# Filler matmuls on TensorE in the attention prologue and in the second layer's attention slots

A Trainium2 kernel in raw Bass, reviewed for correctness before it was run.

## The reference

~~~python
import numpy as np
import jax
import jax.numpy as jnp
def _softmax(x, axis=-1):
    return jax.nn.softmax(x, axis=axis)
def _gelu(x):
    return jax.nn.gelu(x, approximate=True)
def _silu(x):
    return jax.nn.silu(x)
def _sigmoid(x):
    return jax.nn.sigmoid(x)
def _layernorm(x, axis=-1, eps=1e-05):
    m = jnp.mean(x, axis=axis, keepdims=True)
    v = jnp.var(x, axis=axis, keepdims=True)
    return (x - m) / jnp.sqrt(v + eps)
def _scatter_add(tgt, idx, src, axis=0):
    return tgt.at[idx].add(src)
def _segment_sum(src, seg, n):
    return jax.ops.segment_sum(src, seg, n)
kernel_name = 'mk_seq_preln_d2_jaxref_r8_4b84d8'
def setup_inputs(seed: int=0):
    np.random.seed(seed)
    _w = jnp.asarray
    def _L0_attn_setup():
        import jax, jax.numpy as jnp
        import numpy as np
        B, S, D, H = (2, 256, 128, 16)
        DH = D // H
        key = jax.random.key(seed)
        ks = jax.random.split(key, 5)
        scale = 1.0 / np.sqrt(D)
        return {'in_features': jax.random.normal(ks[0], (B, S, D), jnp.float32), 'Wq': jax.random.normal(ks[1], (D, D), jnp.float32) * scale, 'Wk': jax.random.normal(ks[2], (D, D), jnp.float32) * scale, 'Wv': jax.random.normal(ks[3], (D, D), jnp.float32) * scale, 'Wo': jax.random.normal(ks[4], (D, D), jnp.float32) * scale}
    _L0_attn_in = _L0_attn_setup()
    def _L0_ffn_setup():
        import jax, jax.numpy as jnp
        import numpy as np
        NEG_INF = -1e+30
        def _moe_forward(x, router_w, router_b, w1, b1, w2, b2, top_k=2):
            B, S, D = x.shape
            E = router_w.shape[1]
            logits = jnp.einsum('bsd,de->bse', x, router_w) + router_b
            top_vals, top_idx = jax.lax.top_k(logits, top_k)
            keep = jax.nn.one_hot(top_idx, E, dtype=logits.dtype).sum(-2) > 0
            sparse_logits = jnp.where(keep, logits, NEG_INF)
            gating = jax.nn.softmax(sparse_logits, axis=-1)
            xf = x.reshape(-1, D)
            gf = gating.reshape(-1, E)
            h = jax.nn.relu(jnp.einsum('td,edh->eth', xf, w1) + b1[:, None, :])
            y = jnp.einsum('eth,ehd->etd', h, w2) + b2[:, None, :]
            out = jnp.einsum('etd,te->td', y, gf)
            return out.reshape(B, S, D)
        key = jax.random.key(seed)
        ks = jax.random.split(key, 5)
        B, S, D, E, H = (2, 256, 128, 8, 512)
        scale = 0.02
        return {'x': jax.random.normal(ks[0], (B, S, D), dtype=jnp.float32), 'router_w': jax.random.normal(ks[1], (D, E), dtype=jnp.float32) * scale, 'router_b': jnp.zeros((E,), dtype=jnp.float32), 'w1': jax.random.normal(ks[2], (E, D, H), dtype=jnp.float32) * scale, 'b1': jnp.zeros((E, H), dtype=jnp.float32), 'w2': jax.random.normal(ks[3], (E, H, D), dtype=jnp.float32) * scale, 'b2': jnp.zeros((E, D), dtype=jnp.float32)}
    _L0_ffn_in = _L0_ffn_setup()
    def _L1_attn_setup():
        import jax, jax.numpy as jnp
        import numpy as np
        import math
        B, N, E, D = (4, 1024, 128, 64)
        key = jax.random.key(seed)
        kx, kq, kk, kv, ko = jax.random.split(key, 5)
        x = jax.random.normal(kx, (B, N, E), dtype=jnp.float32)
        wq = jnp.sign(jax.random.normal(kq, (D, E), dtype=jnp.float32)) / math.sqrt(E)
        wk = jnp.sign(jax.random.normal(kk, (D, E), dtype=jnp.float32)) / math.sqrt(E)
        wv = jnp.sign(jax.random.normal(kv, (D, E), dtype=jnp.float32)) / math.sqrt(E)
        wo = jnp.sign(jax.random.normal(ko, (E, D), dtype=jnp.float32)) / math.sqrt(D)
        return {'x': x, 'wq': wq, 'wk': wk, 'wv': wv, 'wo': wo}
    _L1_attn_in = _L1_attn_setup()
    def _L1_ffn_setup():
        import jax, jax.numpy as jnp
        import numpy as np
        D_MODEL = 128
        MLP_DIM = 512
        N_EXPERTS = 8
        B, T = (4, 128)
        key = jax.random.key(seed)
        ks = jax.random.split(key, 7)
        scale_in = (1.0 / D_MODEL) ** 0.5
        scale_out = (1.0 / MLP_DIM) ** 0.5
        bound_g = (1.0 / D_MODEL) ** 0.5
        w_gate = jax.random.uniform(ks[0], (D_MODEL, N_EXPERTS), minval=-bound_g, maxval=bound_g, dtype=jnp.float32)
        b_gate = jax.random.uniform(ks[1], (N_EXPERTS,), minval=-bound_g, maxval=bound_g, dtype=jnp.float32)
        W1 = jax.random.uniform(ks[2], (N_EXPERTS, D_MODEL, MLP_DIM), minval=-scale_in, maxval=scale_in, dtype=jnp.float32)
        b1 = jnp.zeros((N_EXPERTS, MLP_DIM), dtype=jnp.float32)
        W2 = jax.random.uniform(ks[3], (N_EXPERTS, MLP_DIM, D_MODEL), minval=-scale_out, maxval=scale_out, dtype=jnp.float32)
        b2 = jnp.zeros((N_EXPERTS, D_MODEL), dtype=jnp.float32)
        x = jax.random.normal(ks[4], (B, T, D_MODEL), dtype=jnp.float32)
        return {'x': x, 'w_gate': w_gate, 'b_gate': b_gate, 'W1': W1, 'b1': b1, 'W2': W2, 'b2': b2}
    _L1_ffn_in = _L1_ffn_setup()
    _d = {'L0_attn_in_features': _L0_attn_in['in_features'], 'L0_attn_Wq': _L0_attn_in['Wq'], 'L0_attn_Wk': _L0_attn_in['Wk'], 'L0_attn_Wv': _L0_attn_in['Wv'], 'L0_attn_Wo': _L0_attn_in['Wo'], 'L0_ffn_router_w': _L0_ffn_in['router_w'], 'L0_ffn_router_b': _L0_ffn_in['router_b'], 'L0_ffn_w1': _L0_ffn_in['w1'], 'L0_ffn_b1': _L0_ffn_in['b1'], 'L0_ffn_w2': _L0_ffn_in['w2'], 'L0_ffn_b2': _L0_ffn_in['b2'], 'L1_attn_wq': _L1_attn_in['wq'], 'L1_attn_wk': _L1_attn_in['wk'], 'L1_attn_wv': _L1_attn_in['wv'], 'L1_attn_wo': _L1_attn_in['wo'], 'L1_ffn_w_gate': _L1_ffn_in['w_gate'], 'L1_ffn_b_gate': _L1_ffn_in['b_gate'], 'L1_ffn_W1': _L1_ffn_in['W1'], 'L1_ffn_b1': _L1_ffn_in['b1'], 'L1_ffn_W2': _L1_ffn_in['W2'], 'L1_ffn_b2': _L1_ffn_in['b2']}
    _x0 = _d['L0_attn_in_features']
    _d['L0_attn_in_features'] = jax.random.normal(jax.random.fold_in(jax.random.key(seed), 1), (16, 256, 128), dtype=_x0.dtype)
    del _x0
    return _d
def reference(L0_attn_in_features, L0_attn_Wq, L0_attn_Wk, L0_attn_Wv, L0_attn_Wo, L0_ffn_router_w, L0_ffn_router_b, L0_ffn_w1, L0_ffn_b1, L0_ffn_w2, L0_ffn_b2, L1_attn_wq, L1_attn_wk, L1_attn_wv, L1_attn_wo, L1_ffn_w_gate, L1_ffn_b_gate, L1_ffn_W1, L1_ffn_b1, L1_ffn_W2, L1_ffn_b2):
    def _L0_attn_ref(in_features, Wq, Wk, Wv, Wo):
        import jax, jax.numpy as jnp
        import numpy as np
        B, S, D, H = (2, 256, 128, 16)
        DH = D // H
        seq_len = in_features.shape[-2]
        q = in_features @ Wq.T
        k = in_features @ Wk.T
        v = in_features @ Wv.T
        def split(x):
            return jnp.moveaxis(x.reshape(*x.shape[:-1], H, DH), -3, -2)
        q, k, v = (split(q), split(k), split(v))
        scores = jnp.einsum('...hqd,...hkd->...hqk', q, k) / np.sqrt(DH)
        causal = jnp.triu(jnp.ones((seq_len, seq_len), bool), k=1)
        scores = jnp.where(causal, jnp.float32(-1000000000.0), scores)
        weights = jax.nn.softmax(scores, axis=-1)
        out = jnp.einsum('...hqk,...hkd->...hqd', weights, v)
        out = jnp.moveaxis(out, -3, -2).reshape(*in_features.shape[:-1], D)
        return out @ Wo.T
    def _L0_ffn_ref(x, router_w, router_b, w1, b1, w2, b2):
        import jax, jax.numpy as jnp
        import numpy as np
        NEG_INF = -1e+30
        def _moe_forward(x, router_w, router_b, w1, b1, w2, b2, top_k=2):
            B, S, D = x.shape
            E = router_w.shape[1]
            logits = jnp.einsum('bsd,de->bse', x, router_w) + router_b
            top_vals, top_idx = jax.lax.top_k(logits, top_k)
            keep = jax.nn.one_hot(top_idx, E, dtype=logits.dtype).sum(-2) > 0
            sparse_logits = jnp.where(keep, logits, NEG_INF)
            gating = jax.nn.softmax(sparse_logits, axis=-1)
            xf = x.reshape(-1, D)
            gf = gating.reshape(-1, E)
            h = jax.nn.relu(jnp.einsum('td,edh->eth', xf, w1) + b1[:, None, :])
            y = jnp.einsum('eth,ehd->etd', h, w2) + b2[:, None, :]
            out = jnp.einsum('etd,te->td', y, gf)
            return out.reshape(B, S, D)
        return _moe_forward(x, router_w, router_b, w1, b1, w2, b2, top_k=2)
    def _L1_attn_ref(x, wq, wk, wv, wo):
        import jax, jax.numpy as jnp
        import numpy as np
        import math
        B, N, E, D = (4, 1024, 128, 64)
        Q = jnp.einsum('bne,de->bnd', x, wq)
        K = jnp.einsum('bne,de->bnd', x, wk)
        V = jnp.einsum('bne,de->bnd', x, wv)
        energy = jnp.einsum('bnd,bne->bde', K, V)
        context = jnp.einsum('bnd,bde->bne', Q, energy)
        context = context * jnp.asarray(math.sqrt(3.0 / D), dtype=context.dtype)
        out = jnp.einsum('bnd,ed->bne', context, wo)
        return out
    def _L1_ffn_ref(x, w_gate, b_gate, W1, b1, W2, b2):
        import jax, jax.numpy as jnp
        import numpy as np
        D_MODEL = 128
        MLP_DIM = 512
        N_EXPERTS = 8
        B, T = (4, 128)
        b, t, d = x.shape
        x_flat = x.reshape(b * t, d)
        logits = x_flat @ w_gate + b_gate
        probs = jax.nn.softmax(logits, axis=-1)
        route_p = jnp.max(probs, axis=-1)
        route_idx = jnp.argmax(probs, axis=-1)
        h = jnp.einsum('nd,edm->enm', x_flat, W1) + b1[:, None, :]
        h = jax.nn.relu(h)
        y = jnp.einsum('enm,emd->end', h, W2) + b2[:, None, :]
        n = b * t
        out = y[route_idx, jnp.arange(n)] * route_p[:, None]
        return out.reshape(b, t, d)
    x = L0_attn_in_features
    x = x + _L0_attn_ref(_layernorm(x, axis=-1), L0_attn_Wq, L0_attn_Wk, L0_attn_Wv, L0_attn_Wo)
    x = x + _L0_ffn_ref(_layernorm(x, axis=-1), L0_ffn_router_w, L0_ffn_router_b, L0_ffn_w1, L0_ffn_b1, L0_ffn_w2, L0_ffn_b2)
    x = x + _L1_attn_ref(_layernorm(x, axis=-1), L1_attn_wq, L1_attn_wk, L1_attn_wv, L1_attn_wo)
    x = x + _L1_ffn_ref(_layernorm(x, axis=-1), L1_ffn_w_gate, L1_ffn_b_gate, L1_ffn_W1, L1_ffn_b1, L1_ffn_W2, L1_ffn_b2)
    return x
_drawn_inputs = setup_inputs
def setup_inputs(seed=0):
    import zlib
    import numpy as np
    out = dict(_drawn_inputs(seed))
    spreads = {'L0_ffn_router_b': (0.0, 0.1),
     'L0_ffn_b1': (0.0, 0.1),
     'L0_ffn_b2': (0.0, 0.1),
     'L1_ffn_b1': (0.0, 0.8),
     'L1_ffn_b2': (0.0, 2.0)}
    factors = {'L1_ffn_w_gate': 8.0, 'L1_ffn_b_gate': 8.0, 'L1_ffn_W1': 8.0, 'L1_ffn_W2': 8.0}
    for name, (base, spread) in spreads.items():
        noise = np.random.default_rng([zlib.crc32(name.encode()), seed]).standard_normal(out[name].shape)
        drawn = base * np.exp(spread * noise) if base else spread * noise
        out[name] = jnp.asarray(drawn.astype(out[name].dtype))
    for name, factor in factors.items():
        out[name] = (out[name] * factor).astype(out[name].dtype)
    return out
~~~

## The kernel before

This version passed the check below.

Parts that the change does not touch are left out, as marked.

~~~python
import concourse.bass as bass
from concourse import mybir
from concourse.alu_op_type import AluOpType as ALU
from contextlib import ExitStack
F32 = mybir.dt.float32
BF16 = mybir.dt.bfloat16
I32 = mybir.dt.int32
ACT = mybir.ActivationFunctionType
AX = mybir.AxisListType
P = 128
NSEQ, S, D = 16, 256, 128
TPS = S // P
NT = NSEQ * TPS
H, DH = 16, 8
NQ = H // 4
EPS = 1e-5
NPART = 3
E = 8
ROUTED = ((0, 6), (6, 8), (14, 8))
LATE = 22
HANDED = 4
YRING = 8
KS = NPART * NPART * DH
KM = KS + NPART
MASKED = -1e30
# ... lines 26 to 37 left out
def causal_attention(nc, t, dram, scratch):
    NU = 12
    NB = 4
    LEAD = 3
    EARLY = LEAD * TPS
    WR, LD = 1, NPART + NPART * NPART
    x, mean, rstd = t["x"], t["mean"], t["rstd"]
    with ExitStack() as ctx:
        def sb(name, shape, dt):
            return ctx.enter_context(nc.sbuf_tensor(name, shape, dt))
        def sem(name):
            return ctx.enter_context(nc.semaphore(name))
# ... lines 50 to 70 left out
        qst, kst, vaug = t["qst"], t["kst"], t["vaug"]
        ident, identb = t["ident"], t["identb"]
        max_ps = ctx.enter_context(nc.psum_tensor("max_ps", [P, 2, 512], F32))
        sc_ps = ctx.enter_context(nc.psum_tensor("sc_ps", [P, 3, 512], F32))
        av_ps = ctx.enter_context(nc.psum_tensor("av_ps", [P, 512], F32))
        mix_ps = ctx.enter_context(nc.psum_tensor("mix_ps", [P, 2, 512], F32))
# ... lines 77 to 134 left out
        def _(pe):
            def transpose_x(c, r, normed):
# ... lines 137 to 144 left out
                for s in range(TPS):
                    last = nc.tensor.transpose(mix_ps[:, bank_of(c), s * P:(s + 1) * P], xn[:, s, :], ident[:])
                last.then_inc(xnT_done, 1)
            def turn_rows(b, g, h, pair):
# ... lines 149 to 157 left out
                for k in range(2):
                    last = nc.tensor.transpose(mix_ps[:, bank, S + k * P:S + (k + 1) * P], rxr[:, i + k, 0, 0:D], ident[:])
                last.then_inc(r_xrT_done, 1)
            def turned(b):
# ... lines 162 to 171 left out
            def rank(g):
                J = 2 * ROUTED[g][1]
# ... lines 174 to 190 left out
                nc.tensor.matmul(mix_ps[:, bank_of(c), S:2 * S], t["wk0"][:], xnT[r][:], start=True, stop=True).then_inc(qk_done, 1)
            def project_v(c, r, normed, projected):
                if turned(c - 1):
                    pe.wait_ge(r_xrT_ready, turned(c - 1))
                pe.wait_ge(xnT_ready, c + 1)
                pe.wait_ge(resid_ready, projected)
                if counts(normed):
                    pe.wait_ge(on_ready, normed * 2)
                if isinstance(c, int) and c == 0:
                    pe.wait_ge(wvo_loaded, 32)
                for s in range(TPS):
                    last = nc.tensor.matmul(mix_ps[:, v_bank(c), s * P:(s + 1) * P], xnT[r][:, s * P:(s + 1) * P],
                                            t["wv0"][:], start=True, stop=True)
                last.then_inc(v_done, 1)
            def unit(c, r, k):
                if k == 0:
                    pe.wait_ge(stack_loaded[r], transfers(c, r, NB, LD))
                if k == 1 and counts(c):
                    pe.wait_ge(mT_ready, c)
                if counts(c * NU + k - 1):
                    pe.wait_ge(unit_reduced, c * NU + k - 1)
                s, h0, n = unit_heads(k)
                keys = P * (s + 1)
                bank = max_ps[:, (k + 1) % 2, :].rearrange("p (h k) -> p h k", k=keys)
                nc.tensor.matmul(bank[:, :, keys - P:keys], identb[:], t["mask_qk"][:, 0:n, :],
                                 start=True, stop=False, skip_group_check=True)
                for j in range(n):
                    last = nc.tensor.matmul(bank[:, j, :], qst[r][0:KS, h0 + j, s * P:(s + 1) * P],
                                            kst[r][0:KS, h0 + j, 0:keys], start=False, stop=True, skip_group_check=True)
                last.then_inc(unit_done, 1)
            def transpose_max(c):
                pe.wait_ge(mparts_ready, c + 1)
                out = max_ps[:, 0, :].bitcast(BF16)
                for s in range(TPS):
                    last = nc.tensor.transpose(out[:, s * P:(s + 1) * P], mpad[:, s, :], identb[:])
                last.then_inc(mT_done, 1)
            def scores(c, r, u):
                if u == 0:
                    pe.wait_ge(stack_loaded[r], transfers(c, r, NB, LD))
                    pe.wait_ge(mrows_loaded, (c + 1) * 16)
                    if c == 0:
                        pe.wait_ge(ones_loaded, 16 * NB)
                for bk in range(3):
                    keys = slice(0, P) if bk < 2 else slice(P, S)
                    if bk != 1 and counts(c * NQ + u):
                        pe.wait_ge(probs_ready, 2 * (c * NQ + u) - (bk == 0))
                    if bk < 2:
                        for n in range(2):
                            h = head_of(u, 2 * bk + n)
                            last = nc.tensor.matmul(sc_ps[:, bk, n * S:(n + 1) * S], kst[r][0:KM, h, keys],
                                                    qst[r][0:KM, h, :], start=True, stop=True)
                    else:
                        for n in range(4):
                            last = nc.tensor.matmul(sc_ps[:, 2, n * P:(n + 1) * P], kst[r][0:KM, head_of(u, n), keys],
                                                    qst[r][0:KM, head_of(u, n), P:S], start=True, stop=True)
                last.then_inc(scores_done, 1)
            def values(c, r, u):
                if u == 0:
                    pe.wait_ge(v_ready, 2 * (c + 1))
                pe.wait_ge(probs_causal, c * NQ + u + 1)
                if u == 0 and counts(c):
                    pe.wait_ge(oT_ready, c)
                col = (u // 2) * S
                for j in range(4):
                    nc.tensor.matmul(av_ps[32 * j:32 * j + 32, col:col + S], vaug[r % 2][:, 0, head_of(u, j), :], pT[u][:, j * S:(j + 1) * S],
                                     start=(u % 2 == 0), stop=False, tile_position=(0, 32 * j), skip_group_check=True)
                for j in range(4):
                    last = nc.tensor.matmul(av_ps[32 * j:32 * j + 32, col + P:col + S], vaug[r % 2][:, 1, head_of(u, j), :],
                                            pT[u][:, 4 * S + j * P:4 * S + (j + 1) * P], start=False, stop=(u % 2 == 1),
                                            tile_position=(0, 32 * j), skip_group_check=True)
                last.then_inc(av_done, 1)
            def transpose_o(c, r):
                pe.wait_ge(oT_ready, c + 1)
                if counts(c):
                    pe.wait_ge(x_added, c)
                pe.wait_ge(v_ready, t_v(c) * 2)
                for s in range(TPS):
                    for u in range(NQ // 2):
                        last = nc.tensor.transpose(mix_ps[:, s, u * P:(u + 1) * P], oT[r % 2][:, u, s * P:(s + 1) * P], ident[:])
                last.then_inc(o_done, 1)
            def t_v(c):
                return c + 2 if not isinstance(c, int) else min(c + 2, NSEQ)
            def transpose_on(c):
                pe.wait_ge(on_ready, 2 * (c + 1))
                for s in range(TPS):
                    last = nc.tensor.transpose(mix_ps[:, 0, s * P:(s + 1) * P], on[:, s, :], ident[:])
                last.then_inc(onT_done, 1)
            def project_out(c):
                if turned(c + 1):
                    pe.wait_ge(r_xrT_ready, turned(c + 1))
                pe.wait_ge(onT_ready, c + 1)
                for s in range(TPS):
                    last = nc.tensor.matmul(mix_ps[:, 0, S + s * P:S + (s + 1) * P], onT[:, s * P:(s + 1) * P],
                                            t["wo0"][:], start=True, stop=True)
                last.then_inc(out_done, 1)
            def prologue():
                transpose_x(0, 0, 0)
                transpose_x(1, 1, 0)
                project_qk(0, 0)
                project_qk(1, 1)
                transpose_x(2, 2, 0)
                project_qk(2, 2)
                project_v(0, 0, 0, 2)
                pe.wait_ge(ident_ready, 3)
                for k in range(NU):
                    unit(0, 0, k)
                transpose_max(0)
            def body(b, r, s1=True, s2=True, s4=True):
                before, after, later = (r - 1) % NB, (r + 1) % NB, (r + LEAD) % NB
                projected = b + LEAD + 1 if s1 else NSEQ
                g, at = stage(b)
                def next_units(*ks):
                    if s2:
                        for k in ks:
                            unit(b + 1, after, k)
                if s4:
                    values(b - 1, before, 3)
                    transpose_max(b)
                next_units(0, 1)
                if s4:
                    transpose_o(b - 1, before)
                next_units(2, 3)
                scores(b, r, 0)
                next_units(4)
                if at == "B":
                    turn_rows(b, g, 0, 0)
                if at == "C":
                    turn_rows(b, g, 1, 0)
                if s1:
                    transpose_x(b + LEAD, later, b)
                if at == "B":
                    turn_rows(b, g, 0, 1)
                if at == "C":
                    turn_rows(b, g, 1, 1)
                if s4:
                    transpose_on(b - 1)
                next_units(5)
                scores(b, r, 1)
                next_units(6)
                if s1:
                    project_qk(b + LEAD, later)
                next_units(7)
                scores(b, r, 2)
                values(b, r, 0)
                next_units(8)
                values(b, r, 1)
                scores(b, r, 3)
                next_units(9, 10)
                if s4:
                    project_out(b - 1)
                if at == "B":
                    logits(b, g, 0)
                if at == "C":
                    logits(b, g, 1)
                if at == "D":
                    rank(g)
                next_units(11)
                values(b, r, 2)
                if s2:
                    project_v(b + 1, after, b, projected)
            def tail(b, r):
                values(b, r, 3)
                transpose_o(b, r)
                transpose_on(b)
                project_out(b)
            run(pe, body, prologue, tail)
        @block.scalar
        def _(act):
            def copy_xT(c, r):
                act.wait_ge(xnT_done, c + 1)
                if counts(c - NB + 1):
                    act.wait_ge(v_done, c - NB + 1)
                if counts(c - NB + 1):
                    act.wait_ge(qk_done, c - NB + 1)
                nc.scalar.copy(xnT[r][:], mix_ps[:, bank_of(c), 0:S]).then_inc(xnT_ready, 1)
            def first_part(c, r):
                act.wait_ge(qk_done, c + 1)
                if counts(c - 1):
                    act.wait_ge(parts_stored[r % 2], transfers(c - 2, r % 2, 2, WR))
                nc.scalar.copy(parts[r % 2][:, :, 0, :], mix_ps[:, bank_of(c), :].rearrange("p (w s) -> p w s", w=2)).then_inc(part1_ready, 1)
            def copy_mT(c, r):
                act.wait_ge(mT_done, c + 1)
                if counts(c * 16):
                    act.wait_ge(mrows_loaded, c * 16)
                nc.scalar.copy(mT[:], max_ps[:, 0, :].bitcast(BF16)[0:NPART * H, 0:S]).then_inc(mT_ready, 1)
            def exp(c, u):
                act.wait_ge(scores_done, c * NQ + u + 1)
                if counts((c - 1) * NQ + u + 1):
                    act.wait_ge(av_done, (c - 1) * NQ + u + 1)
                nc.scalar.activation(pT[u][:, 0:4 * S], sc_ps[:, 0:2, :].rearrange("p a s -> p (a s)"), ACT.Exp,
                                     scale=float(DH) ** -0.5).then_inc(probs_ready, 1)
                nc.scalar.activation(pT[u][:, 4 * S:6 * S], sc_ps[:, 2, :], ACT.Exp, scale=float(DH) ** -0.5).then_inc(probs_ready, 1)
            def take_oT(c, r):
                act.wait_ge(av_done, NQ * (c + 1))
                nc.scalar.copy(oT[r % 2][:].rearrange("p u s -> p (u s)"), av_ps[:]).then_inc(oT_ready, 1)
            def copy_onT(c):
                act.wait_ge(onT_done, c + 1)
                if counts(c):
                    act.wait_ge(out_done, c)
                nc.scalar.copy(onT[:], mix_ps[:, 0, 0:S]).then_inc(onT_ready, 1)
            def route_deviations(g):
                first, n = ROUTED[g]
# ... lines 393 to 475 left out
        def _(dve):
# ... lines 477 to 618 left out
            def take_ranks(g):
                J = 2 * ROUTED[g][1]
# ... lines 621 to 625 left out
            def seat(g):
                first, n = ROUTED[g]
                J = 2 * n
# ... lines 629 to 731 left out
        def _(pool):
# ... lines 733 to 755 left out
            def prologue():
                nc.gpsimd.memset(ones_row[:], 1.0).then_inc(ones_ready, 1)
                nc.gpsimd.memset(ident[:], 0.0).then_inc(blank, 1)
                nc.gpsimd.memset(identb[:], 0.0).then_inc(blank, 1)
                nc.gpsimd.memset(t["mask_qk"][:], 0.0).then_inc(blank, 1)
                pool.wait_ge(blank, 3)
                for name in ("ident", "identb"):
                    nc.gpsimd.affine_select(out=t[name][:], in_=t[name][:], compare_op=ALU.not_equal, fill=1.0,
                                            base=0, pattern=[[-1, P]], channel_multiplier=1).then_inc(ident_ready, 1)
# ... lines 765 to 837 left out
FF = 512
FC = FF // P
CAP = NT * P
RT = P
NTHR = CAP // RT
REGION = CAP + RT
PK = 2 * FF + FC
NOWHERE = 1 << 20
def n_tiles(slots):
    return 2 * (((slots * NT * P - E) // RT + E + 1) // 2)
NCST = E + NTHR + n_tiles(2) + E + E + 1
FIRST_SEQS = LATE // TPS
PHASES = ((0, 10), (10, 18), (18, 36))
SECOND = ((0, 7), (7, 20))
NI1, NI2 = n_tiles(2) // 2, n_tiles(1) // 2
NIT = NI1 + NI2
NFIRST = 26
XRING = 6
# ... lines 856 to 942 left out
DL = 64
SCALED = ((0, 2), (2, 2), (4, 3), (7, 4), (11, 2), (13, 3))
LATER = ((0, 8), (8, 8), (16, 6), (22, 6), (28, 4))
PIECES = ((0, 2), (2, 2), (4, 4), (8, 4), (12, 4), (16, 6), (22, 4), (26, 6))
FIRST_PIECES = 6
# ... lines 948 to 951 left out
def experts(nc, t, dram, ys):
    GT = NT - LATE
    J = 2 * GT
    CUTS = ((0, 4), (4, 4), (8, GT - 8))
    W0, W1, WL = D + 1, 2 * (D + 1), D + E
    SLOT, RING = 32, YRING
    SLOTS = NSEQ + 4
    ts = slice(LATE, NT)
    pads, tidx, ident, wpack = t["pads"], t["tidx"], t["ident"], t["wpack0"]
    queue = (t["queue0"], t["queue1"])
    x, mean, rstd, stats, ntmp, top, filled, cst = (t[n] for n in ("x", "mean", "rstd", "stats", "ntmp", "top", "filled", "cst"))
# ... lines 963 to 966 left out
    with ExitStack() as ctx:
        def sb(name, shape, dt=F32):
            return ctx.enter_context(nc.sbuf_tensor(f"{name}_e", shape, dt))
        def ring(name, shape, n=2, dt=F32):
            return [sb(f"{name}{i}", shape, dt) for i in range(n)]
        def ps(name, shape):
            return ctx.enter_context(nc.psum_tensor(f"{name}_e", shape, F32))
        def sem(name):
            return ctx.enter_context(nc.semaphore(f"{name}_e"))
        xt, xT, hT, yt = ring("xt", [P, 2, W1], XRING), ring("xT", [P, 2 * RT]), ring("hT", [P, 2, FC, RT]), ring("yt", [P, 2, D], RING)
        wb = ring("wb", [P, 2, PK + D], 4)
        go = ring("go", [P, 2], RING, I32)
        back = sb("back", [P, 2, LATE, D])
# ... lines 980 to 990 left out
        pick, place, posf = sb("pick", [P, 9, E], BF16), sb("place", [P, 8, E]), sb("posf", [P, 8])
        h_ps = [ps(f"h_ps{i}", [P, 2, 512]) for i in range(2)]
        xT_ps, l_ps = ps("xT_ps", [P, 512]), ps("l_ps", [P, 512])
        y_ps = [ps(f"y_ps{i}", [P, 512]) for i in range(2)]
        ranks1 = l_ps[:, 0:(J + 1) * E].rearrange("p (j e) -> p j e", e=E)
        x_ps, g_ps, t1_ps = h_ps[1][:, 0, 0:S], h_ps[1][:, 0, S:S + D], h_ps[1][:, 0, S + D:S + 2 * D]
        m_ps = h_ps[1][:, 1, 0:WL]
        o_ps = l_ps[:, 0:TPS * (WL + E)].rearrange("p (s d) -> p s d", s=TPS)
        xt_loaded = [sem(f"xt_loaded{i}") for i in range(XRING)]
# ... lines 1000 to 1025 left out
        def ranks_of(g):
            bank = y_ps[0] if g < 3 else h_ps[1][:, 1, 256:512]
            return bank[:, 0:(LATER[g][1] + 1) * E].rearrange("p (j e) -> p j e", e=E)
        def root_closed(at):
# ... lines 1030 to 1163 left out
        def _(dve):
# ... lines 1165 to 1177 left out
            def copy_w(i, es):
                if i >= 4:
                    dve.wait_ge(y_ready, i - 3)
                for s in range(2):
                    nc.vector.tensor_copy(wb[i % 4][:, s, :], wpack[:, bass.ds(es[s], 1), :].rearrange("p a f -> p (a f)")).then_inc(w_ready, 1)
            def take_y(i):
                dve.wait_ge(y_done, i + 1)
                if i >= RING:
                    dve.wait_ge(y_stored[i % RING], stores(i, i % RING))
                sums = nc.vector.tensor_tensor(yt[i % RING][:], y_ps[i % 2][:, 0:2 * RT].rearrange("p (s d) -> p s d", d=D), wb[i % 4][:, :, PK:PK + D], ALU.add)
                if not layer(i):
                    sums.then_inc(y_ready, 1)
# ... lines 1190 to 1345 left out
            def first_work(i):
# ... lines 1347 to 1366 left out
                if i == 12:
                    nc.vector.tensor_scalar(centre[:], ident[:], -1.0 / D, None, ALU.add).then_inc(centre_ready, 1)
                    nc.vector.memset(pick[:], 0.0)
                    link(nc.vector.tensor_copy(filled[:], region))
# ... lines 1371 to 1429 left out
        def _(act):
# ... lines 1431 to 1435 left out
            def relu(i):
# ... lines 1437 to 1439 left out
                for s in range(2):
                    act.wait_ge(h_done, i * 2 + s + 1)
                    for c in range(FC):
                        last = nc.scalar.activation(hT[i % 2][:, s, c, :], h_ps[h_bank(i)][:, s, c * RT:(c + 1) * RT],
                                                    ACT.Relu, bias=wb[i % 4][:, s, FF + c:FF + c + 1])
                    last.then_inc(hT_ready, 1)
            def take_rows(h):
# ... lines 1447 to 1563 left out
        def _(pe):
            def transpose_in(i):
# ... lines 1566 to 1568 left out
                for s in range(2):
                    last = nc.tensor.transpose(xT_ps[:, s * P:(s + 1) * P], xt[i % XRING][:, s, 0:D], ident[:])
                last.then_inc(xT_done, 1)
            def hidden(i):
# ... lines 1573 to 1575 left out
                for s in range(2):
                    pe.wait_ge(w_ready, i * 2 + s + 1)
                    if i >= NFIRST:
                        pe.wait_ge(hT_ready, (i - 1) * 2 + s + 1)
                    for c in range(FC):
                        last = nc.tensor.matmul(h_ps[h_bank(i)][:, s, c * RT:(c + 1) * RT], wb[i % 4][:, s, c * P:(c + 1) * P],
                                                xT[i % 2][:, s * RT:(s + 1) * RT], start=True, stop=True)
                    last.then_inc(h_done, 1)
            def second(i):
                if i >= 2:
                    pe.wait_ge(y_ready, i - 1)
                if i == NI1:
                    pe.wait_ge(seated, 3)
                for s in range(2):
                    pe.wait_ge(hT_ready, i * 2 + s + 1)
                    for c in range(FC):
                        last = nc.tensor.matmul(y_ps[i % 2][:, s * D:(s + 1) * D], hT[i % 2][:, s, c, :],
                                                wb[i % 4][:, s, FF + FC + c * D:FF + FC + (c + 1) * D], start=(c == 0), stop=(c == FC - 1))
                last.then_inc(y_done, 1)
            def turn_rows(h):
                first, n = CUTS[h]
                pe.wait_ge(xr1_ready, first + n)
                if h:
                    pe.wait_ge(xrT_ready, h)
                for k in range(n):
                    last = nc.tensor.transpose(l_ps[:, k * P:(k + 1) * P], rxr[:, LATE + first + k, 0, 0:D], ident[:])
                last.then_inc(xrT_done, 1)
            def logits():
                pe.wait_ge(xrT_ready, len(CUTS))
                for h, (first, n) in enumerate(CUTS):
                    for k in range(n):
                        last = nc.tensor.matmul(l_ps[:, (first + k) * E:(first + k + 1) * E], xrT[h][:, k * P:(k + 1) * P], t["wr0"][:],
                                                start=True, stop=True)
                last.then_inc(lg1_done, 1)
            def rank_late():
                pe.wait_ge(picked1, 1)
                nc.tensor.matmul(ranks1.rearrange("p j e -> p (j e)"), t["before"][:], pick1[:].rearrange("p j e -> p (j e)"),
                                 start=True, stop=False, skip_group_check=True)
                for j in range(J):
                    last = nc.tensor.matmul(ranks1[:, j + 1:J + 1, :], t["onesb"][:],
                                            pick1[:, j:j + 1, :].to_broadcast([P, J - j, E]), start=False, stop=(j == J - 1),
                                            skip_group_check=True)
                last.then_inc(ranked1, 1)
            def products():
                pe.wait_ge(seated1, 2)
                pe.wait_ge(centre_ready, 1)
                nc.tensor.matmul(l_ps[:, 0:D], t["wkv1"][:, 0:D], t["wq1"][:], start=True, stop=True)
                nc.tensor.matmul(l_ps[:, D:2 * D], t["wkv1"][:, D:2 * D], t["wo1"][:], start=True, stop=True)
                nc.tensor.matmul(l_ps[:, 2 * D:3 * D], t["wo1"][:], t["wkv1"][:, D:2 * D], start=True, stop=True)
                nc.tensor.matmul(l_ps[:, 3 * D:3 * D + E], centre[:], t["wr1"][:], start=True, stop=True).then_inc(ab_done, 1)
            def router():
                pe.wait_ge(ab_ready, 1)
                nc.tensor.matmul(l_ps[:, 3 * D + E:3 * D + 2 * E], BT[:], wrc[:], start=True, stop=True).then_inc(ab_done, 1)
            def turn(i):
                pe.wait_ge(xn_ready, i + 1)
                if i:
                    pe.wait_ge(t1_ready, i)
                else:
                    pe.wait_ge(hT_ready, 2 * NFIRST)
                for s in range(TPS):
                    nc.tensor.transpose(x_ps[:, s * P:(s + 1) * P], xn[i % 2][:, s, :], ident[:])
                for s in range(TPS):
                    last = nc.tensor.matmul(g_ps, xn[i % 2][:, s, :], xn[i % 2][:, s, :], start=(s == 0), stop=(s == TPS - 1))
                last.then_inc(g_done, 1)
            def first_product(i):
                pe.wait_ge(xg_ready, i + 1)
                nc.tensor.matmul(t1_ps, g_sb[i % 2][:], AT[:], start=True, stop=True).then_inc(t1_done, 1)
            def second_product(i):
                pe.wait_ge(t1_ready, i + 1)
                if i:
                    pe.wait_ge(m_ready, i)
                else:
                    pe.wait_ge(ab_ready, 2)
                nc.tensor.matmul(m_ps, t1[i % 2][:], B[:], start=True, stop=True).then_inc(m_done, 1)
            def outputs(i):
                pe.wait_ge(m_ready, i + 1)
                if i:
                    pe.wait_ge(x_added, i)
                for s in range(TPS):
                    last = nc.tensor.matmul(o_ps[:, s, :], xnT[i % 2][:, s * P:(s + 1) * P], m_sb[i % 2][:], start=True, stop=True)
                last.then_inc(o_done, 1)
            def rank(g):
                n = LATER[g][1]
                pe.wait_ge(picked, g + 1)
                if g:
                    pe.wait_ge(seated, g)
                else:
                    pe.wait_ge(y_ready, NI1)
                out = ranks_of(g)
                nc.tensor.matmul(out.rearrange("p j e -> p (j e)"), t["before"][:], pick[:, 0:n + 1, :].rearrange("p j e -> p (j e)"),
                                 start=True, stop=False, skip_group_check=True)
                for j in range(n):
                    last = nc.tensor.matmul(out[:, j + 1:n + 1, :], t["onesb"][:], pick[:, j:j + 1, :].to_broadcast([P, n - j, E]),
                                            start=False, stop=(j == n - 1), skip_group_check=True)
                last.then_inc(ranked, 1)
            def slot_begin(i):
                if i < NSEQ:
                    turn(i)
                if 0 <= i - 1 < NSEQ:
                    second_product(i - 1)
            def slot_end(i):
                if i < NSEQ:
                    first_product(i)
                if 0 <= i - 1 < NSEQ:
                    outputs(i - 1)
                for g in choices(i - 1):
                    rank(g)
            transpose_in(0)
            for i in range(NI1 + 1):
                if i == 0:
                    hidden(0)
                if i + 1 < NI1:
                    transpose_in(i + 1)
                if 0 < i < NI1:
                    hidden(i)
                if i == 4:
                    rank_late()
                if i >= SLOT:
                    slot_begin(i - SLOT)
                if 0 <= i - 1 < NI1:
                    second(i - 1)
                if i >= SLOT:
                    slot_end(i - SLOT)
                if i == 0:
                    turn_rows(0)
                    turn_rows(1)
                if i == 1:
                    turn_rows(2)
                if i == 2:
                    logits()
                if i == 14:
                    products()
                if i == 16:
                    router()
            for i in range(NI1 + 1 - SLOT, SLOTS - 3):
                slot_begin(i)
                slot_end(i)
            transpose_in(NI1)
            for i in range(NI1, NIT + 1):
                if i == NI1:
                    hidden(NI1)
                if i + 1 < NIT:
                    transpose_in(i + 1)
                if NI1 < i < NIT:
                    hidden(i)
                if NI1 <= i - 1:
                    second(i - 1)
                if i < NI1 + 3:
                    slot_begin(SLOTS - 3 + i - NI1)
                    slot_end(SLOTS - 3 + i - NI1)
def program(nc, dram):
    ys = nc.dram_tensor("expert_rows", (2 * NT * P, D), F32).ap()
    scratch = [nc.dram_tensor(f"parts_scratch{i}", (2, NPART, DH, H, S), BF16).ap() for i in range(2)]
    with ExitStack() as ctx:
        t = {"queue0": nc.dram_tensor("expert_queues0", (E * REGION, D + 1), F32).ap(), "queue1": nc.dram_tensor("expert_queues1", (E * REGION, 2 * (D + 1)), F32).ap(), "packs_loaded": ctx.enter_context(nc.semaphore("packs_loaded")), "scattered": ctx.enter_context(nc.semaphore("scattered"))}
        for name in ("scattered_b", "scattered_c", "scattered1", "scattered_d", "tabled"):
            t[name] = ctx.enter_context(nc.semaphore(name))
        t["tails_stored"] = ctx.enter_context(nc.semaphore("tails_stored"))
        t["y_stored"] = [ctx.enter_context(nc.semaphore(f"y_stored{i}")) for i in range(YRING)]
        t["loaded"] = [ctx.enter_context(nc.semaphore(f"loaded{i}")) for i in range(8)]
        def alloc(c, *named):
            for name, shape, dt in named:
                t[name] = c.enter_context(nc.sbuf_tensor(name, shape, dt))
        alloc(ctx, ("x", [P, NT, D], F32), ("stats", [P, NT, 6], F32), ("mean", [P, NT], F32), ("rstd", [P, NT], F32),
              ("ntmp", [P, 5, NT], F32), ("eps", [P, 1], F32), ("ident", [P, P], F32), ("identb", [P, P], BF16),
              ("wr0", [D, E], F32), ("br0", [P, E], F32), ("wr1", [D, E], F32), ("br1", [P, E], F32),
              ("cst", [P, NCST], F32), ("ids", [P, NT, 2], I32), ("tri", [P, 2 * P], F32), ("before", [P, P], BF16), ("onesb", [P, P], BF16),
              ("wq1", [DL, D], F32), ("wkv1", [DL, 2 * D], F32), ("wo1", [DL, D], F32),
              ("gates", [P, 2, NT], F32), ("pads", [P, 2 * NIT], I32), ("tidx", [P, 2, 2 * NIT], I32), ("tails", [P, E], I32), ("nothing", [P, 2 * (D + 1)], F32),
              ("rxr", [P, NT, 2, D + 1], F32), ("rseats", [P, 2, NT], mybir.dt.uint32), ("top", [P, 2, NT], F32), ("filled", [P, E], F32), ("wpack0", [P, E, PK + D], F32))
        t["tables"] = [ctx.enter_context(nc.sbuf_tensor(f"tiles{n}", [P] + shape, F32)) for n, shape in enumerate(
            ([E, NTHR], [2 * E], [2 * E], [NI1, 2 * E], [NI1, 2 * E], *([NI1],) * 5, [2 * E], [E + 1]))]
        with ExitStack() as c1:
            alloc(c1, ("wq0", [D, D], F32), ("wk0", [D, D], F32), ("wv0", [D, D], F32), ("wo0", [D, D], F32),
                  ("mask_qk", [P, 4, P], BF16))
            shared = t["wpack0"][:].rearrange("p e f -> p (e f)").bitcast(BF16)
            for k, name in enumerate(("qst", "kst")):
                t[name] = [shared[:, (2 * k + i) * H * S:(2 * k + i + 1) * H * S].rearrange("p (h s) -> p h s", s=S) for i in range(2)]
                t[name] += [c1.enter_context(nc.sbuf_tensor(f"{name}{i}", [P, H, S], BF16)) for i in range(2, 4)]
            t["vaug"] = [c1.enter_context(nc.sbuf_tensor(f"vaug{i}", [P, TPS, H, 32], F32)) for i in range(2)]
            causal_attention(nc, t, dram, scratch)
        experts(nc, t, dram, ys)
def kernel(**inputs):
    import numpy as _np
    import concourse.bacc as _bacc
    from concourse.bass_utils import run_bass_kernel_spmd as _run
    def lay(a):
        return _np.ascontiguousarray(a)
    def by_feature(w):
        return lay(w.reshape(H, DH, D).transpose(2, 1, 0).reshape(D, D))
    def pack(w1, b1, w2):
        w1, b1, w2 = (_np.asarray(a) for a in (w1, b1, w2))
        parts = [w1, b1.reshape(E, FC, P).transpose(0, 2, 1), w2.reshape(E, FC, P, D).transpose(0, 2, 1, 3).reshape(E, P, FF)]
        return lay(_np.concatenate(parts, axis=2).transpose(1, 0, 2))
    nc = _bacc.Bacc("TRN2", target_bir_lowering=False, num_devices=1)
    i = {k: _np.asarray(v) for k, v in inputs.items()}
    x = i["L0_attn_in_features"]
    ntl = n_tiles(2)
    shape_constants = _np.concatenate([_np.broadcast_to(v, (P, len(v))) for v in (
        E - _np.arange(E), RT * _np.arange(NTHR), _np.arange(ntl), REGION * _np.arange(E), _np.arange(E))]
        + [_np.arange(P)[:, None]], axis=1)
    arrays = {
        "x": lay(x.reshape(NT * P, D)),
        "wq0": by_feature(i["L0_attn_Wq"]), "wk0": by_feature(i["L0_attn_Wk"]),
        "wv0": lay(i["L0_attn_Wv"].T), "wo0": lay(i["L0_attn_Wo"].T),
        "wr0": lay(i["L0_ffn_router_w"]), "br0": lay(i["L0_ffn_router_b"].reshape(1, E)),
        "wr1": lay(i["L1_ffn_w_gate"]), "br1": lay(i["L1_ffn_b_gate"].reshape(1, E)),
        "wq1": lay(i["L1_attn_wq"]), "wkv1": lay(_np.concatenate([i["L1_attn_wk"], i["L1_attn_wv"]], axis=1)),
        "wo1": lay(i["L1_attn_wo"].T),
        "b2r0": lay(i["L0_ffn_b2"]), "b2r1": lay(i["L1_ffn_b2"]),
        "wpack0": pack(i["L0_ffn_w1"], i["L0_ffn_b1"], i["L0_ffn_w2"]),
        "wpack1": pack(i["L1_ffn_W1"], i["L1_ffn_b1"], i["L1_ffn_W2"]),
        "cst": lay(shape_constants.astype(_np.float32)),
        "ids": lay(_np.arange(2)[None, None, :] * (NT * P) + _np.arange(NT)[None, :, None] * P + _np.arange(P)[:, None, None]).astype(_np.int32),
        "tri": lay(_np.concatenate([_np.triu(_np.ones((P, P), _np.float32), 1), _np.ones((P, P), _np.float32)], axis=1)),
    }
    dram = {k: nc.dram_tensor(f"in_{k}", a.shape, mybir.dt.from_np(a.dtype), kind="ExternalInput").ap() for k, a in arrays.items()}
    dram["out"] = nc.dram_tensor("out_x", (NT * P, D), F32, kind="ExternalOutput").ap()
    program(nc, dram)
    r = _run(nc, [{f"in_{k}": a for k, a in arrays.items()}], core_ids=[0])
    return r.results[0]["out_x"].reshape(x.shape)
~~~

## The change

The change keeps the TensorE clock gate open during stretches where the engine mostly waits for others. In the first phase's prologue it issues identity-by-identity products into `av_ps` after each score unit and before `transpose_max(0)`. In the expert phase it issues one filler after `slot_begin` and two after `slot_end` for the slots that run between the two expert layers, multiplying `ident` by an idle weight buffer into the idle `h_ps[0]` bank. Nothing reads the filler results, and no semaphore is added.

~~~diff
--- before.py
+++ after.py
@@ -282,8 +282,11 @@
                 for s in range(TPS):
                     last = nc.tensor.matmul(mix_ps[:, 0, S + s * P:S + (s + 1) * P], onT[:, s * P:(s + 1) * P],
                                             t["wo0"][:], start=True, stop=True)
                 last.then_inc(out_done, 1)
+            def keep_awake(n):
+                for _ in range(n):
+                    nc.tensor.matmul(av_ps[:, 0:P], ident[:], ident[:], start=True, stop=True)
             def prologue():
                 transpose_x(0, 0, 0)
                 transpose_x(1, 1, 0)
                 project_qk(0, 0)
@@ -293,8 +296,10 @@
                 project_v(0, 0, 0, 2)
                 pe.wait_ge(ident_ready, 3)
                 for k in range(NU):
                     unit(0, 0, k)
+                    keep_awake(1)
+                keep_awake(3)
                 transpose_max(0)
             def body(b, r, s1=True, s2=True, s4=True):
                 before, after, later = (r - 1) % NB, (r + 1) % NB, (r + LEAD) % NB
                 projected = b + LEAD + 1 if s1 else NSEQ
@@ -1667,18 +1672,23 @@
                 for j in range(n):
                     last = nc.tensor.matmul(out[:, j + 1:n + 1, :], t["onesb"][:], pick[:, j:j + 1, :].to_broadcast([P, n - j, E]),
                                             start=False, stop=(j == n - 1), skip_group_check=True)
                 last.then_inc(ranked, 1)
-            def slot_begin(i):
+            def keep_awake(n):
+                for _ in range(n):
+                    nc.tensor.matmul(h_ps[0][:, 0, 0:S], ident[:], wb[0][:, 0, 0:S], start=True, stop=True)
+            def slot_begin(i, awake=0):
                 if i < NSEQ:
                     turn(i)
                 if 0 <= i - 1 < NSEQ:
                     second_product(i - 1)
-            def slot_end(i):
+                keep_awake(awake)
+            def slot_end(i, awake=0):
                 if i < NSEQ:
                     first_product(i)
                 if 0 <= i - 1 < NSEQ:
                     outputs(i - 1)
+                keep_awake(awake)
                 for g in choices(i - 1):
                     rank(g)
             transpose_in(0)
             for i in range(NI1 + 1):
@@ -1707,10 +1717,10 @@
                     products()
                 if i == 16:
                     router()
             for i in range(NI1 + 1 - SLOT, SLOTS - 3):
-                slot_begin(i)
-                slot_end(i)
+                slot_begin(i, 1)
+                slot_end(i, 2)
             transpose_in(NI1)
             for i in range(NI1, NIT + 1):
                 if i == NI1:
                     hidden(NI1)
~~~

## The check

The check is the build for the chip, then a run in the instruction-level simulator with its race detector on. The run must end, and the outputs must be finite and agree with the reference within bounds. The ways it can end:

A. it passes
B. a data race: two accesses to the same memory (SBUF, PSUM or DRAM) that nothing orders, a PSUM bank conflict among them
C. a semaphore race: a wait that different increments can meet, or an increment or clear that is not ordered with a wait and can change what the wait sees
D. deadlock or hang: instructions wait on each other for ever, whether the build finds the cycle, the simulator stops, or the run times out
E. NaN or inf turns up in an output or on the way
F. wrong values: finite, but they differ from the reference by more than the check allows
G. a read of memory that was never written or still holds another tile's data, or an access out of bounds
H. the build refuses the kernel: no space, an operand or instruction that the hardware rules do not allow, or a check of the builder such as low-precision accumulation
I. the chip stops the program with an error

## The review, before the run

The Trainium skill's TensorE page says the array clock falls to half rate after an idle window of about 3.4 µs. The purpose is therefore sound. The fillers carry no wait and no increment, so only their operands and outputs need ordering.

**Prologue, `av_ps[:, 0:P]`.** The next writer is `values(0, 0, 0)`, later in the same TensorE stream. The reader is `take_oT`, behind `av_done`. `values` opens each half with `start=(u % 2 == 0)` in all four quadrants, so the bits the fillers set are cleared and their data is overwritten. No accumulation group is open in that bank during the prologue. The open groups of `unit` are in `max_ps`, another bank. Safe.

**Prologue, `ident`.** `pe.wait_ge(ident_ready, 3)` stands before the loop, and `ident` is fully written by then. Operands and output are fp32, 128 columns. Safe.

**Expert phase, `h_ps[0][:, 0, 0:S]`.** The sizes are `NI1 = 36`, `NI2 = 20`, `SLOTS = 20`, so the changed loop is `range(5, 17)`, or 12 slots and 36 fillers. Before slot 5 the stream has issued `second(35)`, which waits `hT_ready >= 72`, so `relu(35)` has left the bank. The attention scratch `x_ps`, `g_ps`, `t1_ps`, `m_ps` lies in `h_ps[1]`; `o_ps` is in `l_ps`; the ranks use `y_ps[0]` or `h_ps[1]`. `hidden(36)` overwrites with `start=True` in TensorE order. No bank conflict is visible.

**Expert phase, `wb[0][:, 0, 0:S]`.** This is a new read of a live ring buffer. Its last contents come from `copy_w(32)`, whose `w_ready` count was already awaited by `hidden(32)`. The data is therefore written and finite.

The next writer is `copy_w(36)`, since 36 % 4 = 0. Its visible guard is `dve.wait_ge(y_ready, i - 3)`, that is `y_ready >= 33`. That covers `second(32)`, the last TensorE reader before this change, and is met long before slot 5 ends. It says nothing about fillers issued in slots 5 to 16.

VectorE can legitimately want that copy early. `SECOND = ((0, 7), (7, 20))` releases 14 tiles first. After 22 token tiles, 22·128 − 8·127 = 1800 rows guarantee 14 full tiles, so their experts are known once group 2 is seated. `pe.wait_ge(seated, 3)` in `second(NI1)` agrees with this.

The last fillers follow `outputs(15)` in slot 16, after its `o_done` increment. A VectorE wait on `o_done >= 16` does not cover them. Only a later TensorE increment would: a `ranked` from slot 16, or `xT_done` from `transpose_in(36)`. `hidden(36)` needs `w_ready >= 73` immediately afterwards, so the natural place for `copy_w(36)` is ahead of a wait on either. The VectorE order is in omitted lines, so this is not proved.

If unordered, a filler's read and VectorE's write of `wb[0]` form a race. The product is thrown away, so the numbers would still be right; the race detector would object.

**Other checks.** `ident` is not rewritten in the expert phase by any code shown. The moving operand has 256 fp32 columns and the output fits one 2 KiB bank. The `keep_awake` names are local to different blocks. Slots 17 to 19 keep `awake=0`. No semaphore count changes, so deadlock is unlikely. The `wb[0]` bytes read are weights, so NaN is unlikely.

**Least trusted place:** the read of `wb[0]` in the second `keep_awake` against `copy_w(NI1)`. A constant such as `ident` as the moving operand would avoid the question; so would a VectorE wait on a TensorE increment placed after the last filler.

Chances: A 0.27, B 0.66, C 0.01, D 0.01, E 0.01, F 0.01, G 0.01, H 0.02, I 0.00.

Forecast: B

## The result

The version failed with a data race.

~~~text
RaceCondition: Single-core race (core 0)
WRITE(wb0_e) without proper synchronization with prior op READ(wb0_e) which is PE instruction #2973, but this WRITE is only synchronized with PE instructions through #2965.
Prior Instruction I-13658 :  PE Matmult out=[dt.float32@h_ps0_e_set:[[1024, 128], [1, 256]]] in=[dt.float32@wb0_e_set:[[2312, 128], [1, 256]], dt.float32@ident_set:[[128, 128], [1, 128]]] start_tensor_calc=True stop_tensor_calc=True tile_size=(128, 128) tile_position=(0, 0) 
Current Instruction I-10215 : DVE TensorCopy out=[dt.float32@wb0_e_set:[[2312, 128], [1, 1156]]] in=[dt.float32@wpack0_set:R[DVE_tmp_10220][[9248, 128], [1, 1156]]]  update:S[w_ready_e]++1
~~~

## The repair

A later version passed the same check. Against the failing version:

~~~diff
--- before.py
+++ after.py
@@ -1669,19 +1669,19 @@
                 out = ranks_of(g)
                 nc.tensor.matmul(out.rearrange("p j e -> p (j e)"), t["before"][:], pick[:, 0:n + 1, :].rearrange("p j e -> p (j e)"),
                                  start=True, stop=False, skip_group_check=True)
                 for j in range(n):
                     last = nc.tensor.matmul(out[:, j + 1:n + 1, :], t["onesb"][:], pick[:, j:j + 1, :].to_broadcast([P, n - j, E]),
                                             start=False, stop=(j == n - 1), skip_group_check=True)
                 last.then_inc(ranked, 1)
             def keep_awake(n):
                 for _ in range(n):
-                    nc.tensor.matmul(h_ps[0][:, 0, 0:S], ident[:], wb[0][:, 0, 0:S], start=True, stop=True)
+                    nc.tensor.matmul(h_ps[0][:, 0, 0:S], ident[:], t["tri"][:], start=True, stop=True)
             def slot_begin(i, awake=0):
                 if i < NSEQ:
                     turn(i)
                 if 0 <= i - 1 < NSEQ:
                     second_product(i - 1)
                 keep_awake(awake)
             def slot_end(i, awake=0):
                 if i < NSEQ:
                     first_product(i)
~~~

## Why

**The fault.** The second `keep_awake` takes its moving operand from a live weight ring:

`nc.tensor.matmul(h_ps[0][:, 0, 0:S], ident[:], wb[0][:, 0, 0:S], start=True, stop=True)`

It has no `then_inc`. VectorE can learn that such a read is over only from the increment of a later TensorE instruction.

**Which accesses meet.** `wb` has four buffers of `[P, 2, PK + D]`. `PK + D` is 2·512 + 4 + 128 = 1156, so a partition row is 2312 elements. Those are the numbers in the message. The read `[[2312, 128], [1, 256]]` is the filler's first 256 columns. The write `[[2312, 128], [1, 1156]]`, which increments `w_ready_e`, is the `s = 0` half of a `copy_w`. The `s = 1` half starts at element 1156 and does not overlap.

**Which trip of `copy_w`.** Buffer 0 is written when `i % 4 == 0`. `NI1` is 36, and the fillers run in `range(NI1 + 1 - SLOT, SLOTS - 3)`, that is slots 5 to 16, after `second(35)`. The copy for 32 was awaited by `hidden(32)`. The copy for 40 waits for `y_ready` to reach 37, which needs `second(36)`, later than every filler on TensorE. So the write is `copy_w(36)`.

**What orders it.** The guard in `copy_w` is `dve.wait_ge(y_ready, i - 3)`, here 33. It was sized for the old last readers of buffer 0, `second(32)` on TensorE and after it `take_y(32)` on VectorE, and every filler comes after `second(35)`. Other waits on VectorE carry the order further, since the message says the write is synchronized through TensorE instruction #2965. The conflicting read is #2973, eight later. Nothing that VectorE had waited on by then lies at or after that filler.

**Why the other direction is harmless.** `hidden(36)` waits for `w_ready` to reach 73, so the real consumer of the new weights is ordered. Only the added readers fall outside the ring's accounting.

**The repair.** One line changes: the moving operand becomes `t["tri"][:]`. `tri` is allocated as `[P, 2 * P]` in F32, so it has the same 256 columns and fills the same output. It holds a constant from the input arrays, and no line shown writes it in the expert phase. The filler no longer touches `wb`, so the pair of accesses is gone. This is a cure, not a silencing, and no wait had to be added.

The repair leaves the prologue fillers into `av_ps`, the output bank `h_ps[0]`, the filler counts and the `awake` arguments as they were. That version passed, so none of those was a fault for this check.

**Not settled.** The message does not name the slot of the reported filler or the increment behind #2965, and the VectorE order around `copy_w(36)` is in omitted lines. The message reports one conflict, so whether further fillers conflicted with the same copy is not shown.

## On a chip

The code suggests no wrong output on a chip: the filler's product is read by nothing and later products in that bank open with `start=True`, while the copy still writes the right weights for `hidden(36)`, which waits on `w_ready`. The architecture page does call unsynchronised access to the same memory a real hazard. The failing version was not run on a chip.

## The review in hindsight

The review forecast B and named the racing pair, the filler's read of `wb[0]` against `copy_w(36)`.

The deciding step was to treat the borrowed operand as a new reader of a ring buffer and to find that buffer's next writer by 36 % 4 = 0. It then checked the writer's guard: `y_ready >= 33` "says nothing about fillers issued in slots 5 to 16". It also saw that the fillers post no increment, so a wait on an earlier `o_done` does not cover those behind it. The message, with the write synchronized only up to eight instructions before the read, has that shape.

It rightly closed `av_ps`, `h_ps[0]` and `ident`, which the repair leaves alone. It marked the VectorE order as unproved, because those lines are omitted.

One detail was left open in its suggested remedy. `ident[:]` has 128 columns, so as it stands it does not match the 256-column output; `tri` fits as it is.

## What to carry to other kernels

An instruction whose result is discarded still reads its operands, and each read makes it a user of that buffer. When filler work is added, find the next writer of every operand and check that its wait covers the last filler, not only the last useful reader. An instruction without an increment is not covered by an earlier increment of its engine; look for one on a later engine instruction or on a drain, since an increment on a trailing nop, with no drain or covering wait of that engine in between, does not signal completion. A constant that is not rewritten removes the question of the next writer; its load must still be ordered before the filler, and the filler's output needs its own check.
